# Pacing the DMAs that zero the `agg` buffer in the edge part

A Trainium2 kernel in raw Bass, reviewed for correctness before it was run.

## The reference

~~~python
import numpy as np
import jax
import jax.numpy as jnp
def _softmax(x, axis=-1):
    return jax.nn.softmax(x, axis=axis)
def _gelu(x):
    return jax.nn.gelu(x, approximate=True)
def _silu(x):
    return jax.nn.silu(x)
def _sigmoid(x):
    return jax.nn.sigmoid(x)
def _layernorm(x, axis=-1, eps=1e-05):
    m = jnp.mean(x, axis=axis, keepdims=True)
    v = jnp.var(x, axis=axis, keepdims=True)
    return (x - m) / jnp.sqrt(v + eps)
def _scatter_add(tgt, idx, src, axis=0):
    return tgt.at[idx].add(src)
def _segment_sum(src, seg, n):
    return jax.ops.segment_sum(src, seg, n)
kernel_name = 'mk_gnn_resnorm_d1_gnn_r32_5a24e3'
def setup_inputs(seed: int=0):
    np.random.seed(seed)
    _w = jnp.asarray
    def _rec_inputs():
        import jax
        import jax.numpy as jnp
        _gk = jax.random.key(seed)
        x = -0.0003713 + 1 * jax.random.normal(jax.random.fold_in(_gk, 1), (50000, 256), jnp.float32)
        src = jax.random.randint(jax.random.fold_in(_gk, 2), (25000,), 0, 50000, jnp.int32)
        dst = jax.random.randint(jax.random.fold_in(_gk, 3), (25000,), 0, 50000, jnp.int32)
        _o = jnp.argsort(dst, stable=True)
        src = src[_o]
        dst = dst[_o]
        return (x, src, dst)
    x, src, dst = _rec_inputs()
    def _L0_gnn_setup():
        import jax, jax.numpy as jnp
        import numpy as np
        N = 50000
        E = 15625
        D = 256
        key = jax.random.key(seed)
        ks = jax.random.split(key, 12)
        s = 0.02
        x = jax.random.normal(ks[0], (N, D), dtype=jnp.float32)
        edge_index = jax.random.randint(ks[1], (2, E), 0, N, dtype=jnp.int64)
        W1 = jax.random.normal(ks[2], (D, 2 * D), dtype=jnp.float32) * s
        b1 = jax.random.normal(ks[3], (D,), dtype=jnp.float32) * s
        W2 = jax.random.normal(ks[4], (D, D), dtype=jnp.float32) * s
        b2 = jax.random.normal(ks[5], (D,), dtype=jnp.float32) * s
        w_ih = jax.random.normal(ks[6], (3 * D, D), dtype=jnp.float32) * s
        w_hh = jax.random.normal(ks[7], (3 * D, D), dtype=jnp.float32) * s
        b_ih = jax.random.normal(ks[8], (3 * D,), dtype=jnp.float32) * s
        b_hh = jax.random.normal(ks[9], (3 * D,), dtype=jnp.float32) * s
        gamma = jnp.ones((D,), dtype=jnp.float32)
        beta = jnp.zeros((D,), dtype=jnp.float32)
        return {'x': x, 'edge_index': edge_index, 'W1': W1, 'b1': b1, 'W2': W2, 'b2': b2, 'w_ih': w_ih, 'w_hh': w_hh, 'b_ih': b_ih, 'b_hh': b_hh, 'gamma': gamma, 'beta': beta}
    _L0_gnn_all = _L0_gnn_setup()
    _L0_gnn_in = {k: v for k, v in _L0_gnn_all.items() if k in ('W1', 'b1', 'W2', 'b2', 'w_ih', 'w_hh', 'b_ih', 'b_hh', 'gamma', 'beta')}
    del _L0_gnn_all
    return {'x': x, 'src': src, 'dst': dst, 'L0_gnn_W1': _L0_gnn_in['W1'], 'L0_gnn_b1': _L0_gnn_in['b1'], 'L0_gnn_W2': _L0_gnn_in['W2'], 'L0_gnn_b2': _L0_gnn_in['b2'], 'L0_gnn_w_ih': _L0_gnn_in['w_ih'], 'L0_gnn_w_hh': _L0_gnn_in['w_hh'], 'L0_gnn_b_ih': _L0_gnn_in['b_ih'], 'L0_gnn_b_hh': _L0_gnn_in['b_hh'], 'L0_gnn_gamma': _L0_gnn_in['gamma'], 'L0_gnn_beta': _L0_gnn_in['beta']}
def reference(x, src, dst, L0_gnn_W1, L0_gnn_b1, L0_gnn_W2, L0_gnn_b2, L0_gnn_w_ih, L0_gnn_w_hh, L0_gnn_b_ih, L0_gnn_b_hh, L0_gnn_gamma, L0_gnn_beta):
    import jax
    import jax.numpy as jnp
    def _L0_gnn_ref(x, edge_index, W1, b1, W2, b2, w_ih, w_hh, b_ih, b_hh, gamma, beta):
        import jax, jax.numpy as jnp
        import numpy as np
        N = 50000
        E = 15625
        D = 256
        n_nodes = x.shape[0]
        row, col = (edge_index[0], edge_index[1])
        h = jnp.concatenate([x[row], x[col]], axis=-1)
        msgs = jax.nn.silu(h @ W1.T + b1) @ W2.T + b2
        agg = jax.ops.segment_sum(msgs, row, num_segments=n_nodes)
        cnt = jax.ops.segment_sum(jnp.ones((row.shape[0], 1), x.dtype), row, num_segments=n_nodes)
        agg = agg / (cnt + 1e-08)
        gi = agg @ w_ih.T + b_ih
        gh = x @ w_hh.T + b_hh
        i_r, i_z, i_n = jnp.split(gi, 3, axis=-1)
        h_r, h_z, h_n = jnp.split(gh, 3, axis=-1)
        r = jax.nn.sigmoid(i_r + h_r)
        z = jax.nn.sigmoid(i_z + h_z)
        n = jnp.tanh(i_n + r * h_n)
        x_new = (1.0 - z) * n + z * x
        mu = jnp.mean(x_new, axis=-1, keepdims=True)
        var = jnp.var(x_new, axis=-1, keepdims=True)
        return gamma * (x_new - mu) / jnp.sqrt(var + 1e-05) + beta
    edge_index = jnp.stack([src, dst])
    x = _layernorm(x + _L0_gnn_ref(x, edge_index, L0_gnn_W1, L0_gnn_b1, L0_gnn_W2, L0_gnn_b2, L0_gnn_w_ih, L0_gnn_w_hh, L0_gnn_b_ih, L0_gnn_b_hh, L0_gnn_gamma, L0_gnn_beta), axis=-1)
    return x
_drawn_inputs = setup_inputs
def setup_inputs(seed=0):
    import zlib
    import numpy as np
    out = dict(_drawn_inputs(seed))
    spreads = {'L0_gnn_gamma': (1.0, 0.2), 'L0_gnn_beta': (0.0, 0.1)}
    factors = {'L0_gnn_W1': 7.124,
     'L0_gnn_b1': 8.0,
     'L0_gnn_W2': 6.93,
     'L0_gnn_b2': 8.0,
     'L0_gnn_w_ih': 6.699,
     'L0_gnn_b_ih': 5.35,
     'L0_gnn_b_hh': 8.0}
    for name, (base, spread) in spreads.items():
        noise = np.random.default_rng([zlib.crc32(name.encode()), seed]).standard_normal(out[name].shape)
        drawn = base * np.exp(spread * noise) if base else spread * noise
        out[name] = jnp.asarray(drawn.astype(out[name].dtype))
    for name, factor in factors.items():
        out[name] = (out[name] * factor).astype(out[name].dtype)
    return out
~~~

## The kernel before

This version passed the check below.

Parts that the change does not touch are left out, as marked.

~~~python
from contextlib import ExitStack
import concourse.bass as bass
from concourse import mybir
F32 = mybir.dt.float32
F32R = mybir.dt.float32r
BF16 = mybir.dt.bfloat16
I32 = mybir.dt.int32
ALU = mybir.AluOpType
ACT = mybir.ActivationFunctionType
P = 128
D = 256
KD = D // P
GATES = 3 * KD
EPS_COUNT = 1e-8
EPS_NORM = 1e-5
TILES = 2
PAIR = TILES * P
SUM = D + 2
AGG = D + 8
BLOCK = 512
ROWS = BLOCK // P
HH, IH, W1C = 0, KD * GATES * P, 2 * KD * GATES * P
W_COLS = W1C + 2 * KD * KD * P
BANK = 512
UNROLL = 4
TOTALS = 8
class Gate:
    def __init__(self, engine, passed):
        self.engine, self.passed = engine, passed
    def take_waits(self):
        self.engine.sem_inc(self.passed, 1)
class Turn:
    def __init__(self, i, c, unroll=2):
        self.i, self.c, self.unroll = i, c, unroll
    def at(self, d):
        return Turn(self.i, self.c + d, self.unroll)
    @property
    def n(self):
        return self.unroll * self.i + self.c
    def below(self, n):
        return isinstance(self.n, int) and self.n < n
    @property
    def slot(self):
        return self.c % 2
    @property
    def slot4(self):
        return self.c % 4
    @property
    def slot8(self):
        return self.c % 8
    @property
    def use(self):
        return self.i + self.c // self.unroll
def turns(engine, step, first, last, end, unroll=2):
    for c in range(first):
        step(Turn(0, c, unroll), peeled=c)
    rounds = (last + 1 - first) // unroll
    with engine.Fori(0, rounds) as i:
        for c in range(unroll):
            step(Turn(i, first + c, unroll), peeled=None)
    for c in range(first + unroll * rounds, end):
        step(Turn(0, c, unroll), peeled=c)
def gnn_layer(nc, x, src, dst, w1, b1, w2, b2, w_ih, w_hh, b_ih, b_hh, gamma, beta, out):
    N, E = x.shape[0], src.shape[0]
    per_partition = -(-E // P)
    per_partition += per_partition % TILES
    pairs = per_partition // TILES
    full = E // per_partition
    rest = E - full * per_partition
    blocks = -(-N // BLOCK)
    last_parts = (N - (blocks - 1) * BLOCK) // ROWS
    spare = N
    padding = spare + TILES * P
    agg_rows = padding + 16
    agg = nc.dram_tensor("agg", (agg_rows, AGG), F32).ap()
    with ExitStack() as whole:
        def keep(name, shape, dt):
            return whole.enter_context(nc.sbuf_tensor(name, shape, dt))
        ident = keep("ident", [P, P], F32)
        w_hi = keep("w_hi", [P, W_COLS], F32R)
        w_lo = keep("w_lo", [P, W_COLS], F32R)
        gate_bias = keep("gate_bias", [P, 2, GATES], F32)
        rz_bias = keep("rz_bias", [P, 2 * KD], F32)
        gamma_b = keep("gamma_b", [P, D], F32)
        beta_b = keep("beta_b", [P, D], F32)
        ps_a = whole.enter_context(nc.psum_tensor("ps_a", [P, 2, BANK], F32))
        ps_b = whole.enter_context(nc.psum_tensor("ps_b", [P, 2, BANK], F32))
        ps_c = whole.enter_context(nc.psum_tensor("ps_c", [P, BANK], F32))
        ps_d = whole.enter_context(nc.psum_tensor("ps_d", [P, BANK], F32))
        ps_e = whole.enter_context(nc.psum_tensor("ps_e", [P, 2, BANK], F32))
        edge_part(nc, x, src, dst, w1, b1, w2, b2, w_ih, w_hh, b_ih, b_hh, gamma, beta, agg,
                  per_partition, pairs, full, rest, spare, padding,
                  ident, w_hi, w_lo, gate_bias, rz_bias, gamma_b, beta_b,
                  ps_a, ps_b, ps_c, ps_d, ps_e)
        node_part(nc, x, agg, out, blocks, last_parts,
                  ident, w_hi, w_lo, gate_bias, rz_bias, gamma_b, beta_b,
                  ps_a, ps_b, ps_c, ps_d, ps_e)
def edge_part(nc, x, src, dst, w1, b1, w2, b2, w_ih, w_hh, b_ih, b_hh, gamma, beta, agg,
              per_partition, pairs, full, rest, spare, padding,
              ident, w_hi, w_lo, gate_bias, rz_bias, gamma_b, beta_b,
              ps_a, ps_b, ps_c, ps_d, ps_e):
    N = x.shape[0]
    with ExitStack() as ctx:
        def sb(name, shape, dt):
            return ctx.enter_context(nc.sbuf_tensor(name, shape, dt))
        def sem(name):
            return ctx.enter_context(nc.semaphore(name))
        agg_cols = agg.shape[0] * AGG // P
        agg_by_p = agg.rearrange("r d -> (r d)").rearrange("(p c) -> p c", p=P)
        clears = AGG // 8
        clear_cols = agg_cols // clears
        assert clear_cols * clears == agg_cols
        zeros = sb("zeros", [P, clear_cols], F32)
        w2_t = sb("w2_t", [P, KD, D], F32)
        b1_c = sb("b1_c", [P, KD], F32)
        b2_b = sb("b2_b", [P, D], F32)
        src_raw = sb("src_raw", [P, per_partition], I32)
        dst_raw = sb("dst_raw", [P, per_partition], I32)
        rows_f = sb("rows_f", [P, per_partition], F32)
        gather_idx = sb("gather_idx", [P, pairs, 2 * TILES], I32)
        scatter_idx = sb("scatter_idx", [P, pairs * TILES], I32)
        spare_f = sb("spare_f", [P, TILES], F32)
        to_spare = sb("to_spare", [P, per_partition], F32)
        repeats = sb("repeats", [P, per_partition], F32)
        ones = sb("ones", [P, 1], BF16)
        earlier = sb("earlier", [P, 4, P], BF16)
        four_rows = sb("four_rows", [P, 2, 4], F32)
        same_all = sb("same_all", [P, pairs, 3, P], BF16)
        same_earlier = sb("same_earlier", [P, 2, 4, P], BF16)
        same_across = sb("same_across", [P, 2, 2, P], BF16)
        gidx = sb("gidx", [P, 4, 2 * TILES], I32)
        sidx = sb("sidx", [P, TOTALS, TILES], I32)
        xe = sb("xe", [P, 4, 2 * TILES, D], F32)
        w_cols_n = (GATES * D, GATES * D, 2 * KD * D)
        assert sum(w_cols_n) == 4 * 2 * TILES * D
        xe_flat = xe[:].rearrange("p s j d -> p (s j d)")
        w_hh_n = xe_flat[:, 0:w_cols_n[0]].rearrange("p (m k) -> p m k", m=GATES)
        w_ih_n = xe_flat[:, w_cols_n[0]:sum(w_cols_n[:2])].rearrange("p (m k) -> p m k", m=GATES)
        w1_n = xe_flat[:, sum(w_cols_n[:2]):].rearrange("p (m k) -> p m k", m=KD)
        w2_n = sb("w2_n", [P, KD, D], F32)
        xt_hi = sb("xt_hi", [P, 2, 2 * KD, PAIR], F32R)
        xt_lo = sb("xt_lo", [P, 2, 2 * KD, PAIR], F32R)
        sig = sb("sig", [P, 2, KD, PAIR], F32)
        hid = sb("hid", [P, 2, KD, PAIR], F32)
        msg = sb("msg", [P, 2, TILES, SUM], F32)
        same = sb("same", [P, 2, 3, P], F32R)
        msg_hi = sb("msg_hi", [P, 2, TILES, SUM], F32R)
        msg_lo = sb("msg_lo", [P, 2, TILES, SUM], F32R)
        total = sb("total", [P, TOTALS, TILES, SUM], F32)
        xt_ps = [ps_a, ps_b]
        hid_ps, msg_ps, total_ps = ps_c, ps_d, ps_e
        w_ps = [ps_a[:, 0], ps_a[:, 1], ps_b[:, 0], ps_b[:, 1]]
        rows_ps = [ps_c, ps_d]
        repeats_ps = ps_e[:, 0]
        pool_passed = sem("pool_passed")
        zeroed_tile = sem("zeroed_tile")
        cleared = sem("cleared")
        weights_in = sem("weights_in")
        bias_in = sem("bias_in")
        edges_in = sem("edges_in")
        pads_set = sem("pads_set")
        ident_zero = sem("ident_zero")
        consts_set = sem("consts_set")
        keys = sem("keys")
        w_turned = sem("w_turned")
        w_hi_done = sem("w_hi_done")
        w_lo_done = sem("w_lo_done")
        four_copied = sem("four_copied")
        rows_spread = sem("rows_spread")
        same_set = sem("same_set")
        masked = sem("masked")
        across_set = sem("across_set")
        repeats_counted = sem("repeats_counted")
        scatter_step = sem("scatter_step")
        scatter_set = sem("scatter_set")
        gidx_set = sem("gidx_set")
        gathered = [sem(f"gathered{s}") for s in range(4)]
        xt_turned = sem("xt_turned")
        xt_hi_set = sem("xt_hi_set")
        xt_lo_set = sem("xt_lo_set")
        hid_summed = sem("hid_summed")
        sig_set = sem("sig_set")
        hid_set = sem("hid_set")
        msg_summed = sem("msg_summed")
        msg_set = sem("msg_set")
        msg_hi_set = sem("msg_hi_set")
        msg_lo_set = sem("msg_lo_set")
        same_f_set = sem("same_f_set")
        total_summed = sem("total_summed")
        total_set = sem("total_set")
        added = sem("added")
        chunks = [(w_hh_n, k, m) for k in range(KD) for m in range(GATES)]
        chunks += [(w_ih_n, k, m) for k in range(KD) for m in range(GATES)]
        chunks += [(w1_n, k, m) for k in range(2 * KD) for m in range(KD)]
        chunks += [(w2_n, k, m) for k in range(KD) for m in range(KD)]
        groups = [chunks[g:g + 4] for g in range(0, len(chunks), 4)]
        split_groups = W_COLS // BANK
        quads = per_partition // 4
        assert per_partition % 4 == 0 and pairs % 2 == 0 and len(groups) == split_groups + 1
        block = ctx.enter_context(nc.Block())
        @block.sync
        def _(sp):
            sp.wait_ge(pads_set, 2)
            for raw, edge in ((src_raw, src), (dst_raw, dst)):
                sp.dma_start(raw[0:full, :], edge[0:full * per_partition].rearrange(
                    "(p c) -> p c", p=full)).then_inc(edges_in, 16)
                if rest:
                    sp.dma_start(raw[full:full + 1, 0:rest], edge[full * per_partition:].rearrange(
                        "(p c) -> p c", p=1)).then_inc(edges_in, 16)
            for nat, w in ((w_hh_n, w_hh), (w_ih_n, w_ih), (w1_n, w1), (w2_n, w2)):
                sp.dma_start(nat[:], w.rearrange("(m p) k -> p m k", p=P)).then_inc(weights_in, 16)
            with nc.allow_non_contiguous_dma(reason="a few bias columns"):
                sp.dma_start(b1_c[:], b1.rearrange("(c p) -> p c", p=P)).then_inc(bias_in, 16)
                sp.dma_start(gate_bias[:, 0], b_ih.rearrange("(c p) -> p c", p=P)).then_inc(bias_in, 16)
                sp.dma_start(gate_bias[:, 1], b_hh.rearrange("(c p) -> p c", p=P)).then_inc(bias_in, 16)
            for row, v in ((b2_b, b2), (gamma_b, gamma), (beta_b, beta)):
                sp.dma_start(row[:], v.rearrange("(a d) -> a d", a=1).to_broadcast([P, D])).then_inc(bias_in, 16)
            sp.wait_ge(zeroed_tile, 1)
            with sp.Fori(0, clears) as c:
                sp.dma_start(agg_by_p[:, bass.ds(c * clear_cols, clear_cols)], zeros[:]).then_inc(cleared, 16)
        @block.gpsimd
        def _(pool):
            pool.memset(src_raw[:], padding).then_inc(pads_set, 1)
            pool.memset(dst_raw[:], 0).then_inc(pads_set, 1)
            pool.memset(ident[:], 0.0).then_inc(ident_zero, 1)
            pool.memset(earlier[:], 1.0).then_inc(ident_zero, 1)
            pool.memset(ones[:], 1.0).then_inc(consts_set, 1)
            pool.wait_ge(ident_zero, 2)
            pool.affine_select(out=ident[:], in_=ident[:], compare_op=ALU.not_equal, fill=1.0, base=0,
                               pattern=[[-1, P]], channel_multiplier=1).then_inc(consts_set, 1)
            pool.affine_select(out=earlier[:], in_=earlier[:], compare_op=ALU.is_gt, fill=0.0, base=0,
                               pattern=[[0, 4], [1, P]], channel_multiplier=-1).then_inc(consts_set, 1)
            pool.iota(spare_f[:], [[P, TILES]], base=spare, channel_multiplier=1,
                      allow_small_or_imprecise_dtypes=True).then_inc(consts_set, 1)
            pool.memset(msg[:, :, :, D:SUM], 1.0).then_inc(consts_set, 1)
            gate = Gate(pool, pool_passed)
            def gather(t, first, end):
                if first == 0:
                    pool.wait_ge(gidx_set, t.n + 1)
                    if not t.below(4):
                        pool.wait_ge(xt_turned, t.n - 3)
                    gate.take_waits()
                for j in range(first, end):
                    pool.indirect_dma_start(
                        out=xe[:, t.slot4, j, :], out_offset=None, in_=x[:, :],
                        in_offset=bass.IndirectOffsetOnAxis(ap=gidx[:, t.slot4, j:j + 1], axis=0),
                    ).then_inc(gathered[t.slot4], 16)
            def add(t):
                pool.wait_ge(total_set, 2 * (t.n + 1))
                if not t.below(1):
                    pool.wait_ge(added, 16 * TILES * t.n)
                gate.take_waits()
                for tile in range(TILES):
                    pool.indirect_dma_start(
                        out=agg[:, :], in_=total[:, t.slot8, tile, :], in_offset=None,
                        out_offset=bass.IndirectOffsetOnAxis(ap=sidx[:, t.slot8, tile:tile + 1], axis=0),
                        compute_op=ALU.add,
                    ).then_inc(added, 16)
            LAG, CATCH_UP = 12, 6
            def step(t, peeled):
                if peeled == 0:
                    pool.wait_ge(w_turned, len(groups))
                if peeled == LAG:
                    pool.wait_ge(cleared, 16 * clears)
                if peeled is None or peeled < pairs - CATCH_UP:
                    if peeled is None or peeled >= LAG:
                        add(t.at(-LAG))
                    gather(t, 0, 2 * TILES)
                elif peeled < pairs:
                    behind = peeled - (pairs - CATCH_UP) - LAG
                    add(t.at(behind))
                    gather(t, 0, TILES)
                    add(t.at(behind + 1))
                    gather(t, TILES, 2 * TILES)
                else:
                    add(t.at(CATCH_UP - LAG))
            turns(pool, step, LAG + 1, pairs - CATCH_UP - 1, pairs + LAG - CATCH_UP, TOTALS)
            pool.wait_ge(added, 16 * TILES * pairs)
        @block.scalar
        def _(act):
            for g, group in enumerate(groups):
                act.wait_ge(w_turned, g + 1)
                if g < split_groups:
                    act.copy(w_hi[:, g * BANK:(g + 1) * BANK], w_ps[g % 4]).then_inc(w_hi_done, 1)
                else:
                    act.copy(w2_t[:].rearrange("p k d -> p (k d)"), w_ps[g % 4]).then_inc(w_hi_done, 1)
            act.wait_ge(bias_in, 96)
            act.wait_ge(keys, 3)
            def copy_rows(t, peeled):
                if not t.below(2):
                    act.wait_ge(rows_spread, t.n - 1)
                act.copy(four_rows[:, t.slot], rows_f[:, bass.ds(t.n * 4, 4)]).then_inc(four_copied, 1)
            turns(act, copy_rows, 3, quads - 2, quads)
            def split_x(t):
                act.wait_ge(xt_turned, t.n + 1)
                if not t.below(2):
                    act.wait_ge(hid_summed, t.n - 1)
                act.copy(xt_hi[:, t.slot].rearrange("p k e -> p (k e)"),
                         xt_ps[t.slot][:].rearrange("p k e -> p (k e)")).then_inc(xt_hi_set, 1)
            def step(t, peeled):
                first = peeled == 0
                if first:
                    split_x(t)
                if peeled is None or peeled < pairs:
                    act.wait_ge(hid_summed, t.n + 1)
                    if peeled is None or peeled >= 2:
                        act.wait_ge(hid_set, t.n - 1)
                    for m in range(KD):
                        ins = act.activation(sig[:, t.slot, m], hid_ps[:, m * PAIR:(m + 1) * PAIR],
                                             ACT.Sigmoid, bias=b1_c[:, m:m + 1])
                    ins.then_inc(sig_set, 1)
                if peeled is None or peeled + 1 < pairs:
                    split_x(t.at(1))
                if peeled is None or peeled < pairs:
                    if peeled == 0:
                        act.wait_ge(scatter_set, 1)
                    if peeled is None or peeled >= 2:
                        act.wait_ge(total_summed, t.n - 1)
                    act.copy(same[:, t.slot], same_all[:, bass.ds(t.n, 1)].rearrange("p q s e -> p (q s) e")
                             ).then_inc(same_f_set, 1)
                if peeled is None or 1 <= peeled <= pairs:
                    u = t.at(-1)
                    act.wait_ge(msg_set, u.n + 1)
                    if peeled is None or peeled >= 3:
                        act.wait_ge(total_summed, u.n - 1)
                    act.copy(msg_hi[:, u.slot], msg[:, u.slot]).then_inc(msg_hi_set, 1)
                if peeled is None or peeled >= 2:
                    u = t.at(-2)
                    act.wait_ge(total_summed, u.n + 1)
                    if peeled is None or peeled >= TOTALS + 2:
                        act.wait_ge(added, 16 * TILES * (u.n - TOTALS + 1))
                    act.copy(sidx[:, u.slot8], scatter_idx[:, bass.ds(u.n * TILES, TILES)]).then_inc(total_set, 1)
                    act.copy(total[:, u.slot8], total_ps[:, :, 0:SUM]).then_inc(total_set, 1)
            turns(act, step, TOTALS + 3, pairs - 5, pairs + 2, TOTALS)
        @block.tensor
        def _(pe):
            pe.wait_ge(consts_set, 5)
            pe.wait_ge(weights_in, 64)
            for g, group in enumerate(groups):
                if g >= 4:
                    pe.wait_ge(w_hi_done, g - 3)
                    pe.wait_ge(w_lo_done, g - 3)
                for c, (nat, k, m) in enumerate(group):
                    ins = pe.transpose(w_ps[g % 4][:, c * P:(c + 1) * P], nat[:, m, k * P:(k + 1) * P], ident[:])
                ins.then_inc(w_turned, 1)
            def spread(t):
                pe.wait_ge(four_copied, t.n + 1)
                if not t.below(2):
                    pe.wait_ge(across_set, t.n - 1)
                for j in range(4):
                    ins = pe.transpose(rows_ps[t.slot][:, j * P:(j + 1) * P],
                                       four_rows[:, t.slot, j:j + 1].to_broadcast([P, P]), ident[:])
                ins.then_inc(rows_spread, 1)
            def count_repeats(t):
                pe.wait_ge(masked, t.n + 1)
                pe.wait_ge(across_set, t.n + 1)
                for j in range(4):
                    second = j % TILES
                    ins = pe.matmul(repeats_ps[:, bass.ds(t.n * 4 + j, 1)], same_earlier[:, t.slot, j],
                                    ones[:], start=True, stop=not second)
                    if second:
                        ins = pe.matmul(repeats_ps[:, bass.ds(t.n * 4 + j, 1)], same_across[:, t.slot, j // TILES],
                                        ones[:], start=False, stop=True)
                ins.then_inc(repeats_counted, 1)
            def leader_step(t, peeled):
                if peeled is None or peeled < quads:
                    spread(t)
                if peeled is None or peeled >= 2:
                    count_repeats(t.at(-2))
            turns(pe, leader_step, 4, quads - 1, quads + 2)
            def turn_x(t):
                pe.wait_ge(gathered[t.slot4], 64 * (t.use + 1))
                if not t.below(2):
                    pe.wait_ge(xt_hi_set, t.n - 1)
                    pe.wait_ge(xt_lo_set, t.n - 1)
                for e in range(TILES):
                    for k in range(2 * KD):
                        ins = pe.transpose(
                            xt_ps[t.slot][:].rearrange("p a (b e) -> p (a b) e", b=2)[:, k, e * P:(e + 1) * P],
                            xe[:, t.slot4, 2 * e + k // KD, (k % KD) * P:(k % KD + 1) * P], ident[:])
                ins.then_inc(xt_turned, 1)
            def hidden(t, peeled):
                pe.wait_ge(xt_hi_set, t.n + 1)
                pe.wait_ge(xt_lo_set, t.n + 1)
                if peeled is None or peeled >= 1:
                    pe.wait_ge(hid_set, t.n)
                for m in range(KD):
                    acc = hid_ps[:, m * PAIR:(m + 1) * PAIR]
                    for k in range(2 * KD):
                        cols = slice(W1C + (k * KD + m) * P, W1C + (k * KD + m + 1) * P)
                        pe.matmul(acc, w_hi[:, cols], xt_hi[:, t.slot, k], start=(k == 0), stop=False)
                        pe.matmul(acc, w_hi[:, cols], xt_lo[:, t.slot, k], start=False, stop=False)
                        ins = pe.matmul(acc, w_lo[:, cols], xt_hi[:, t.slot, k], start=False,
                                        stop=(k == 2 * KD - 1))
                ins.then_inc(hid_summed, 1)
            def message(t, peeled):
                pe.wait_ge(hid_set, t.n + 1)
                if peeled is None or peeled >= 2:
                    pe.wait_ge(msg_set, t.n)
                for j in range(TILES):
                    for k in range(KD):
                        ins = pe.matmul(msg_ps[:, j * D:(j + 1) * D], hid[:, t.slot, k, j * P:(j + 1) * P],
                                        w2_t[:, k], start=(k == 0), stop=(k == KD - 1))
                ins.then_inc(msg_summed, 1)
            def sums(t, peeled):
                pe.wait_ge(msg_hi_set, t.n + 1)
                pe.wait_ge(msg_lo_set, t.n + 1)
                pe.wait_ge(same_f_set, t.n + 1)
                if peeled is None or peeled >= 3:
                    pe.wait_ge(total_set, 2 * t.n)
                for part in (msg_hi, msg_lo):
                    pe.matmul(total_ps[:, 0, 0:SUM], same[:, t.slot, 0], part[:, t.slot, 0],
                              start=(part is msg_hi), stop=False)
                    pe.matmul(total_ps[:, 0, 0:SUM], same[:, t.slot, 1], part[:, t.slot, 1],
                              start=False, stop=(part is msg_lo))
                for part in (msg_hi, msg_lo):
                    ins = pe.matmul(total_ps[:, 1, 0:SUM], same[:, t.slot, 2], part[:, t.slot, 1],
                                    start=(part is msg_hi), stop=(part is msg_lo))
                ins.then_inc(total_summed, 1)
            def step(t, peeled):
                if peeled == 0:
# ... lines 422 to 525 left out
def node_part(nc, x, agg, out, blocks, last_parts,
              ident, w_hi, w_lo, gate_bias, rz_bias, gamma_b, beta_b,
              ps_a, ps_b, ps_c, ps_d, ps_e):
    with ExitStack() as ctx:
        def sb(name, shape, dt):
            return ctx.enter_context(nc.sbuf_tensor(name, shape, dt))
        def sem(name):
            return ctx.enter_context(nc.semaphore(name))
# ... lines 534 to 617 left out
        @block.sync
        def _(sp):
            def load(t, parts):
                if not t.below(2):
                    sp.wait_ge(x_turned, t.n - 1)
                    sp.wait_ge(x_beta_set, t.n - 1)
                sp.dma_start(x_in[0:parts, t.slot], rows_of(x, t.n, parts)).then_inc(x_landed[t.slot], 16)
                if not t.below(2):
                    sp.wait_ge(mean_set, t.n - 1)
                sp.dma_start(a_in[0:parts, t.slot], rows_of(agg, t.n, parts)).then_inc(a_landed[t.slot], 16)
            def store(t, parts):
                sp.wait_ge(result_set, t.n + 1)
                sp.dma_start(rows_of(out, t.n, parts), result[0:parts, t.slot]).then_inc(stored[t.slot], 16)
            def step(t, peeled):
                if peeled == 0:
# ... lines 633 to 636 left out
                if norms(peeled):
                    store(t.at(-1), last_parts if peeled == blocks else P)
            steps(sp, step)
            sp.wait_ge(stored[0], 16 * ((blocks + 1) // 2))
            sp.wait_ge(stored[1], 16 * (blocks // 2))
        @block.gpsimd
        def _(pool):
# ... lines 644 to 937 left out
_INS = ["x", "src", "dst", "L0_gnn_W1", "L0_gnn_b1", "L0_gnn_W2", "L0_gnn_b2", "L0_gnn_w_ih", "L0_gnn_w_hh",
        "L0_gnn_b_ih", "L0_gnn_b_hh", "L0_gnn_gamma", "L0_gnn_beta"]
def kernel(**inputs):
    import numpy as _np
    import concourse.bacc as _bacc
    from concourse import mybir as _mybir
    from concourse.bass_utils import run_bass_kernel_spmd as _run
    nc = _bacc.Bacc("TRN2", target_bir_lowering=False, num_devices=1)
    arrays, args = {}, []
    for name in _INS:
        a = _np.ascontiguousarray(inputs[name])
        arrays[f"in_{name}_dram"] = a
        args.append(nc.dram_tensor(f"in_{name}_dram", a.shape, _mybir.dt.from_np(a.dtype), kind="ExternalInput").ap())
    shape = inputs["x"].shape
    args.append(nc.dram_tensor("out_0_dram", shape, _mybir.dt.float32, kind="ExternalOutput").ap())
# ... lines 953 to 956 left out
~~~

## The change

The scatter-add target `agg` in DRAM must be zero before the first accumulating DMA. Earlier, the SP queue issued all 33 zeroing DMAs back to back in one loop. This version issues two up front, and then issues each further one only after the count in `cleared` shows that an earlier one has finished. About two clears are then outstanding at a time, so these large stores crowd the shared DMA engines less while index loads, weight loads and gathers run. The total count in `cleared` that GpSimd waits for is unchanged.

~~~diff
--- before.py
+++ after.py
@@ -215,10 +215,15 @@
                 sp.dma_start(gate_bias[:, 1], b_hh.rearrange("(c p) -> p c", p=P)).then_inc(bias_in, 16)
             for row, v in ((b2_b, b2), (gamma_b, gamma), (beta_b, beta)):
                 sp.dma_start(row[:], v.rearrange("(a d) -> a d", a=1).to_broadcast([P, D])).then_inc(bias_in, 16)
             sp.wait_ge(zeroed_tile, 1)
-            with sp.Fori(0, clears) as c:
+            def clear(c):
                 sp.dma_start(agg_by_p[:, bass.ds(c * clear_cols, clear_cols)], zeros[:]).then_inc(cleared, 16)
+            clear(0)
+            clear(1)
+            with sp.Fori(0, clears - 2) as c:
+                sp.wait_ge(cleared, 16 * (c + 1))
+                clear(c + 2)
         @block.gpsimd
         def _(pool):
             pool.memset(src_raw[:], padding).then_inc(pads_set, 1)
             pool.memset(dst_raw[:], 0).then_inc(pads_set, 1)
~~~

## The check

The check is the build for the chip, then a run in the instruction-level simulator with its race detector on. The run must end, and the outputs must be finite and agree with the reference within bounds. The ways it can end:

A. it passes
B. a data race: two accesses to the same memory (SBUF, PSUM or DRAM) that nothing orders, a PSUM bank conflict among them
C. a semaphore race: a wait that different increments can meet, or an increment or clear that is not ordered with a wait and can change what the wait sees
D. deadlock or hang: instructions wait on each other for ever, whether the build finds the cycle, the simulator stops, or the run times out
E. NaN or inf turns up in an output or on the way
F. wrong values: finite, but they differ from the reference by more than the check allows
G. a read of memory that was never written or still holds another tile's data, or an access out of bounds
H. the build refuses the kernel: no space, an operand or instruction that the hardware rules do not allow, or a check of the builder such as low-precision accumulation
I. the chip stops the program with an error

## The review, before the run

**Counts and bounds.** `AGG` is 264, so `clears = AGG // 8` is 33. `agg_rows` is 50000 + 256 + 16 = 50272, `agg_cols` is 50272·264/128 = 103686, and `clear_cols` is 3142.
- The new code issues `clear(0)`, `clear(1)` and 31 trips of `clear(c + 2)`, with c from 0 to 30, so chunks 0 to 32 are each cleared once.
- The last chunk starts at 32·3142 = 100544 and ends at 103686, exactly the row's end. Nothing is out of bounds or left unwritten.

**Consumer of the clears.** GpSimd's `pool.wait_ge(cleared, 16 * clears)` waits for 528, and 33·16 = 528. No add can start before every clear has landed. This wait has one meaning, because it needs every increment there is.

**Deadlock.** On trip c, SP has issued c + 2 clears, worth 16(c + 2), and waits for 16(c + 1). The wait depends only on DMAs already issued. SP has no later work in the shown part of this block that another engine needs first. Safe.

**Source buffer.** `zeros` is written before `sp.wait_ge(zeroed_tile, 1)` and is only read by the clears. The destinations are disjoint column ranges. No data race arises among the clears, and the new wait protects no bytes.

**Build.** `wait_ge` with a loop expression and `bass.ds` on a loop expression are already used in the passing kernel, for instance `act.wait_ge(hid_summed, t.n + 1)` and `bass.ds(t.n * 4, 4)`. `clear` is called with both an int and a loop expression, and both forms work in `c * clear_cols`. No SBUF or PSUM is added.

**Numerics.** The values written are the same, so there is no change and no NaN source.

**The new wait itself.** This is the place that deserves the least trust: `sp.wait_ge(cleared, 16 * (c + 1))`.
- At trip 0, `clear(0)` and `clear(1)` are both in flight and both add 16 to `cleared`. The wait asks for 16.
- Each clear spans 128 partitions on both sides, so it runs on 16 DMA engines, and each engine posts its own +1. Sixteen can be all of `clear(0)`, all of `clear(1)`, or nine of one and seven of the other.
- The Trainium skill's page "DMA: Bandwidth & Descriptors" says that completion is not FIFO per issuing engine. It also says that two in-flight DMAs sharing a semaphore can let a wait for 16·(k+1) pass before DMA k has landed. Being on the same SP queue does not order them.
- Each later trip has the same shape: clears up to c + 1 are issued and the wait asks for one DMA's worth less. All 31 waits are therefore ambiguous.

The rest of the kernel avoids this pattern.
- `gathered` has one semaphore per slot. `x_landed`, `a_landed` and `stored` are indexed by slot.
- `weights_in` and `bias_in` are waited on only at their totals, 64 and 96.
- `added` is waited on at partial counts, but `pool.wait_ge(added, 16 * TILES * t.n)` drains all earlier adds before the next pair is issued. The value 32k therefore identifies adds 0 to k − 1.
- Before the change, `cleared` had only the wait at its total. The edit introduces the first partial-count wait over concurrent DMA increments.

No bytes depend on the wait, so final values would be right either way. A detector that reports only memory conflicts would stay quiet. One that checks whether a wait's value pins down which increments met it would report `cleared` at the first trip. Two semaphores alternating by parity, each with one DMA in flight, would remove the ambiguity.

Chances: A 0.25, B 0.03, C 0.67, D 0.02, E 0.005, F 0.01, G 0.005, H 0.01, I 0.00.

Forecast: C.

## The result

The version failed with a semaphore race.

~~~text
SemaphoreRace: SP (I-5327) waits for semaphore $102 cleared >= 16, which can be met by SP (I-68) (incremented it to 16) and also by SP (I-69) (incremented it to 32): on hardware the wait may pass after either.
~~~

## The repair

A later version passed the same check. Against the failing version:

~~~diff
--- before.py
+++ after.py
@@ -101,19 +101,19 @@
               ps_a, ps_b, ps_c, ps_d, ps_e):
     N = x.shape[0]
     with ExitStack() as ctx:
         def sb(name, shape, dt):
             return ctx.enter_context(nc.sbuf_tensor(name, shape, dt))
         def sem(name):
             return ctx.enter_context(nc.semaphore(name))
         agg_cols = agg.shape[0] * AGG // P
         agg_by_p = agg.rearrange("r d -> (r d)").rearrange("(p c) -> p c", p=P)
-        clears = AGG // 8
+        clears = 2 * (AGG // 8)
         clear_cols = agg_cols // clears
         assert clear_cols * clears == agg_cols
         zeros = sb("zeros", [P, clear_cols], F32)
         w2_t = sb("w2_t", [P, KD, D], F32)
         b1_c = sb("b1_c", [P, KD], F32)
         b2_b = sb("b2_b", [P, D], F32)
         src_raw = sb("src_raw", [P, per_partition], I32)
         dst_raw = sb("dst_raw", [P, per_partition], I32)
         rows_f = sb("rows_f", [P, per_partition], F32)
@@ -148,19 +148,19 @@
         msg_lo = sb("msg_lo", [P, 2, TILES, SUM], F32R)
         total = sb("total", [P, TOTALS, TILES, SUM], F32)
         xt_ps = [ps_a, ps_b]
         hid_ps, msg_ps, total_ps = ps_c, ps_d, ps_e
         w_ps = [ps_a[:, 0], ps_a[:, 1], ps_b[:, 0], ps_b[:, 1]]
         rows_ps = [ps_c, ps_d]
         repeats_ps = ps_e[:, 0]
         pool_passed = sem("pool_passed")
         zeroed_tile = sem("zeroed_tile")
-        cleared = sem("cleared")
+        cleared = [sem("cleared0"), sem("cleared1")]
         weights_in = sem("weights_in")
         bias_in = sem("bias_in")
         edges_in = sem("edges_in")
         pads_set = sem("pads_set")
         ident_zero = sem("ident_zero")
         consts_set = sem("consts_set")
         keys = sem("keys")
         w_turned = sem("w_turned")
         w_hi_done = sem("w_hi_done")
@@ -210,25 +210,26 @@
             for nat, w in ((w_hh_n, w_hh), (w_ih_n, w_ih), (w1_n, w1), (w2_n, w2)):
                 sp.dma_start(nat[:], w.rearrange("(m p) k -> p m k", p=P)).then_inc(weights_in, 16)
             with nc.allow_non_contiguous_dma(reason="a few bias columns"):
                 sp.dma_start(b1_c[:], b1.rearrange("(c p) -> p c", p=P)).then_inc(bias_in, 16)
                 sp.dma_start(gate_bias[:, 0], b_ih.rearrange("(c p) -> p c", p=P)).then_inc(bias_in, 16)
                 sp.dma_start(gate_bias[:, 1], b_hh.rearrange("(c p) -> p c", p=P)).then_inc(bias_in, 16)
             for row, v in ((b2_b, b2), (gamma_b, gamma), (beta_b, beta)):
                 sp.dma_start(row[:], v.rearrange("(a d) -> a d", a=1).to_broadcast([P, D])).then_inc(bias_in, 16)
             sp.wait_ge(zeroed_tile, 1)
-            def clear(c):
-                sp.dma_start(agg_by_p[:, bass.ds(c * clear_cols, clear_cols)], zeros[:]).then_inc(cleared, 16)
-            clear(0)
-            clear(1)
-            with sp.Fori(0, clears - 2) as c:
-                sp.wait_ge(cleared, 16 * (c + 1))
-                clear(c + 2)
+            def clear(c, half):
+                sp.dma_start(agg_by_p[:, bass.ds(c * clear_cols, clear_cols)], zeros[:]).then_inc(cleared[half], 16)
+            clear(0, 0)
+            clear(1, 1)
+            with sp.Fori(1, clears // 2) as c:
+                for half in range(2):
+                    sp.wait_ge(cleared[half], 16 * c)
+                    clear(2 * c + half, half)
         @block.gpsimd
         def _(pool):
             pool.memset(src_raw[:], padding).then_inc(pads_set, 1)
             pool.memset(dst_raw[:], 0).then_inc(pads_set, 1)
             pool.memset(ident[:], 0.0).then_inc(ident_zero, 1)
             pool.memset(earlier[:], 1.0).then_inc(ident_zero, 1)
             pool.memset(ones[:], 1.0).then_inc(consts_set, 1)
             pool.wait_ge(ident_zero, 2)
             pool.affine_select(out=ident[:], in_=ident[:], compare_op=ALU.not_equal, fill=1.0, base=0,
@@ -260,19 +261,20 @@
                         out=agg[:, :], in_=total[:, t.slot8, tile, :], in_offset=None,
                         out_offset=bass.IndirectOffsetOnAxis(ap=sidx[:, t.slot8, tile:tile + 1], axis=0),
                         compute_op=ALU.add,
                     ).then_inc(added, 16)
             LAG, CATCH_UP = 12, 6
             def step(t, peeled):
                 if peeled == 0:
                     pool.wait_ge(w_turned, len(groups))
                 if peeled == LAG:
-                    pool.wait_ge(cleared, 16 * clears)
+                    for half in range(2):
+                        pool.wait_ge(cleared[half], 16 * (clears // 2))
                 if peeled is None or peeled < pairs - CATCH_UP:
                     if peeled is None or peeled >= LAG:
                         add(t.at(-LAG))
                     gather(t, 0, 2 * TILES)
                 elif peeled < pairs:
                     behind = peeled - (pairs - CATCH_UP) - LAG
                     add(t.at(behind))
                     gather(t, 0, TILES)
                     add(t.at(behind + 1))
~~~

## Which parts matter

Each of these was run through the same check:

- only the part of the repair at lines 110 to 110 (from `clears = AGG // 8`) of the failing version: failed with a semaphore race, as before
- the repair without its part at lines 110 to 110 (from `clears = AGG // 8`) of the failing version: produced NaN or inf ("NonfiniteError: agg has 3142 nan elements, 2.324514678030303%")

## Why

The fault is the pacing wait together with the two clears issued ahead of it:

`clear(0)`
`clear(1)`
`sp.wait_ge(cleared, 16 * (c + 1))`

Both clears add 16 to the same semaphore, and no wait on `cleared` stands between them. The loop's first trip has c = 0, so its wait asks for 16. Only those two clears have been issued by then, so they are the I-68 and I-69 of the message. In the simulated run one took the count to 16 and the other to 32. Nothing in the code orders their completions, so either one can supply the 16. A count of 16(c + 1) therefore does not show that clear c has finished.

Later trips have the same shape. At trip c, c + 2 clears have been issued, worth 16(c + 2), and the wait asks for 16(c + 1), one clear's worth less than was issued. The message names only the wait for 16; that the other 30 waits would be reported too is not run. The earlier version had only GpSimd's wait for 16 · 33 = 528, which needs every increment, and it passed.

The repair gives each parity its own semaphore. In the repaired loop, when SP reaches `sp.wait_ge(cleared[half], 16 * c)`, exactly c clears have been issued on that semaphore: one before the loop and c − 1 in earlier trips. The wait asks for all of them. Each semaphore therefore has at most one clear in flight, and a value that meets the wait has one meaning. This cures the fault rather than hiding it, because the count now proves that the named clear has landed. GpSimd's wait becomes one wait per half at `16 * (clears // 2)`, that is 528 on each, the total of 33 clears per half.

The change to `clears` does not touch the race. Applied alone, it failed with the semaphore race as before. The two-way loop needs it all the same, because 33 is odd. With 33, `sp.Fori(1, clears // 2)` runs c = 1 to 15, so chunks 0 to 31 are cleared and chunk 32 is not. GpSimd would wait for 256 per half, and 16 clears per half supply exactly that, so nothing hangs.

The run without that line reported "agg has 3142 nan elements, 2.324514678030303%". One uncleared chunk is 3142 columns in each partition's strip. The percentage gives 135168 elements, which is 512 rows of 264. Rows 0 to 511 of `agg` contain just one uncleared tail, elements 100544 to 103685, so the numbers fit a read of a 512-row block in the node part. The code of `rows_of` is left out, so the exact reading instruction is not settled.

With 66 clears, `clear_cols` is 1571 and 66 · 1571 = 103686, so the assert holds and chunks 0 to 65 are all covered. Keeping 33 chunks and clearing the last one after the loop, with GpSimd waiting for 16 · 17 and 16 · 16, should also serve; not run.

The evidence does not settle whether pacing the clears makes the kernel faster.

## On a chip

Wrong values are not to be expected: the partial waits guard no bytes, and GpSimd still waits for all 528 before the first add (from the code). The skill page on DMA says the engines of one DMA finish independently and completion is not FIFO per issuing engine, so the wait could pass with neither clear complete, and a lagging engine could leave parts of more than two clears outstanding. The harm would be to the pacing only; not run.

## The review in hindsight

The review was right. The deciding step was counting what was in flight at the wait: "At trip 0, `clear(0)` and `clear(1)` are both in flight and both add 16 to `cleared`. The wait asks for 16." The tool reported exactly that wait and those two increments. The review also kept apart two questions that are easy to merge: whether any bytes depend on the wait, and whether the wait's value identifies an increment.

Its suggested cure, "Two semaphores alternating by parity", is sound but leaves one detail open. The review had already worked out that `clears` is 33, but did not say that an odd count needs care under a split by parity. The run of the repair without the change to `clears` shows what a loop over pairs costs when the count is odd: one chunk is never zeroed and NaN turns up in `agg`.

## What to carry to other kernels

When a change adds a wait on a DMA semaphore for less than everything issued so far, list the DMAs that can be in flight on it at that point, and ask whether the awaited count can be reached by more than one mix of their increments. If it can, the value does not say which one landed, even if they come from one queue; use one semaphore per in-flight slot, or drain the earlier DMAs before issuing more, as `added` does. The wait here was reported even though no data depended on it. When a loop is then split over two semaphores, recount the coverage: with an odd number of pieces, a loop over pairs sized by `// 2` drops one unless the last is handled apart.
